# A change to a kernel

A Trainium2 kernel in raw Bass. Each change is traced through the code before it is run; then its result is given, and at the end why.

## The inputs

The reference program's inputs, by name, type and shape:

~~~text
x: float32 [16, 128, 256]
ctx_1024: float32 [16, 128, 256]
g_xattn: float32 [1]
g_ffn: float32 [1]
L0_ffn_router_w: float32 [256, 8]
L0_ffn_w1: float32 [8, 256, 1024]
L0_ffn_b1: float32 [8, 1024]
L0_ffn_w2: float32 [8, 1024, 256]
L0_ffn_b2: float32 [8, 256]
~~~

## The kernel

This version passes the check below. Parts that the changes do not touch are left out, as marked.

~~~python
import math
from contextlib import ExitStack
import numpy as np
import concourse.bass as bass
from concourse import mybir
ALU = mybir.AluOpType
ACT = mybir.ActivationFunctionType
AX = mybir.AxisListType
F32 = mybir.dt.float32
BF16 = mybir.dt.bfloat16
I32 = mybir.dt.int32
U32 = mybir.dt.uint32
P = 128
B, S, D = 16, 128, 256
HEADS, HD = 16, 16
E, H, TOPK = 8, 1024, 2
TOKENS = B * S
DC = D // P
HC = H // P
ROWS = 2 * P
# ... lines 21 to 26 stand in the diff
IDENT = 4 * D
CAUSAL = IDENT + P
IOTA = CAUSAL + P
TOKEN1 = IOTA + P
SPARE1 = TOKEN1 + B
BELOW8 = SPARE1 + 1
NCONST = BELOW8 + E
IDENT_B, BEFORE_B, ONES_B, NCONST_B = 0, P, 2 * P, 3 * P
def constants():
    half = HD // 2
    base = (np.arange(0, HD, 2, dtype=np.float32) + np.float32(0.4 * HD)) / np.float32(1.4 * HD)
    pos = np.arange(S, dtype=np.float64)
    scale = base.astype(np.float64)[None, :] ** (pos / 512.0)[:, None]
    freq = (1.0 / 10000.0 ** (np.arange(half, dtype=np.float32) / np.float32(half))).astype(np.float32)
    angle = (pos[:, None].astype(np.float32) * freq[None, :]).astype(np.float64)
    gamma = (1.0 - np.exp(np.linspace(math.log(1 / 32), math.log(1 / 512), HEADS))).astype(np.float32)
    decay = gamma.astype(np.float64)[None, :] ** pos[:, None]
    c = np.zeros((P, NCONST), np.float32)
    for at_cos, at_sin, factor in ((CQ, SQ, decay[:, :, None] * scale[:, None, :]),
                                   (CK, SK, 1 / (decay[:, :, None] * scale[:, None, :]))):
# ... lines 47 to 51 left out
    c[:, CAUSAL:CAUSAL + P] = np.triu(np.ones((P, P)))
    c[:, IOTA:IOTA + P] = np.arange(P)
    c[:, TOKEN1:TOKEN1 + B] = 1 + np.arange(P)[:, None] + P * np.arange(B)
    c[:, SPARE1] = 1 + TOKENS + np.arange(P)
# ... lines 56 to 61 left out
def swapped(ap):
    return ap.rearrange("p (a b) -> p a b", b=2)[:, :, ::-1]
def pairs(ap):
    return ap.rearrange("p (a b) -> p a b", b=2)
def build(nc, x, ctx, gates, router_w, w1, b1, w2, b2, const, const_b, out):
    with ExitStack() as stack:
        def sb(name, shape, dt):
            return stack.enter_context(nc.sbuf_tensor(name, shape, dt))
        def psum(name, shape, dt=F32):
            return stack.enter_context(nc.psum_tensor(name, shape, dt))
        def sem(name):
            return stack.enter_context(nc.semaphore(name))
        def sem2(name):
            return [sem(f"{name}{par}") for par in range(2)]
        x_rows = x.rearrange("b s d -> (b s) d")
        ctx_rows = ctx.rearrange("b s d -> (b s) d")
        w1_rows = w1.rearrange("e d h -> (e d) h")
        w2_rows = w2.rearrange("e h d -> (e h) d")
        normed_dram = nc.dram_tensor("normed_rows", [TOKENS, 2 * D], BF16, kind="Internal").ap()
        cst = sb("cst", [P, NCONST], F32)
        cstb = sb("cstb", [P, NCONST_B], BF16)
        gate = sb("gate", [P, 2], F32)
        minus_half = sb("minus_half", [P, 1], F32)
        rw = sb("rw", [P, DC, E], F32)
        b1c = sb("b1c", [P, E * HC], F32)
        zero_rows = sb("zero_rows", [P, D], F32)
        w1s = sb("w1s", [P, E * 2 * DC * H], BF16)
        w2s = sb("w2s", [P, E * 2 * HC * D], BF16)
        raw = sb("raw", [P, 4 * H], F32)
        raw1 = [raw[:, par * H:(par + 1) * H] for par in range(2)]
# ... lines 92 to 100 stand in the diff
        rstd1 = sb("rstd1", [P, 1], F32)
        rotary = sb("rotary", [P, 5 * D], F32)
        xn, turn, kturn, qrot, krot = (rotary[:, n * D:(n + 1) * D] for n in range(5))
        ksplit = sb("ksplit", [P, HEADS, 2, HD], BF16)
        qhi = sb("qhi", [P, HEADS, 2, HD], BF16)
        qlo = sb("qlo", [P, HEADS, 2, HD], BF16)
        kqT = sb("kqT", [P, 3, 4, P], BF16)
# ... lines 108 to 120 stand in the diff
        ties = sb("ties", [P, B * E], F32)
        first = sb("first", [P, B], F32)
        best = sb("best", [P, TOPK, B], F32)
        onehot = sb("onehot", [P, TOPK, B, E], F32)
        chosen = sb("chosen", [P, B + 1, E], BF16)
        count_i = sb("count_i", [P, E], I32)
# ... lines 127 to 145 left out
        slot_gate = table[:, 1, :]
# ... lines 147 to 150 left out
        gather_now = [[sb(f"gather_now{p}{half}", [P, 1], I32) for half in range(2)] for p in range(2)]
        scatter_now = [sb(f"scatter_now{half}", [P, 1], I32) for half in range(2)]
        tile_ge = sb("tile_ge", [1, TCOLS, E], F32)
        tile_exp = sb("tile_exp", [1, TCOLS], F32)
        tile_expert = sb("tile_expert", [1, TCOLS], I32)
        rows_in = [seq_in[:, 2 * p * D:2 * (p + 1) * D].bitcast(BF16).rearrange("p (h d) -> p h d", h=2)
                   for p in range(2)]
        rowsT = [rotary[:, 2 * p * D:2 * (p + 1) * D].bitcast(BF16).rearrange("p (s c n) -> p s c n", s=2, c=DC)
                 for p in range(2)]
        gelu_even = sb("gelu_even", [P, 2, HC, ROWS], BF16)
# ... lines 161 to 174 stand in the diff
        t_ps = bank[4][:, :].bitcast(BF16)
        y_ps = [bank[5], bank[6]]
        const_in, gates_in, b2_in = sem("const_in"), sem("gates_in"), sem("b2_in")
# ... lines 178 to 184 stand in the diff
        kqT_made, kqT_ok, qlT_ok = sem("kqT_made"), sem("kqT_ok"), sem("qlT_ok")
        score_made = sem("score_made")
        s0_ok, copied, selected = sem("s0_ok"), sem("copied"), sem("selected")
        pv_made, x1_ok = sem("pv_made"), sem("x1_ok")
        x1_out, x2_out = sem2("x1_out"), sem2("x2_out")
        stats2_ok, mean2_ok, veps2_ok, rstd2_ok = sem("stats2_ok"), sem("mean2_ok"), sem("veps2_ok"), sem("rstd2_ok")
        x2n_ok, x2hi_ok, x2lo_ok = sem("x2n_ok"), sem("x2hi_ok"), sem("x2lo_ok")
        x2T_made, x2T_ok, logit_made, logit_ok = sem("x2T_made"), sem("x2T_ok"), sem("logit_made"), sem("logit_ok")
        w1hi_ok, w1lo_ok, w2hi_ok, w2lo_ok = sem("w1hi_ok"), sem("w1lo_ok"), sem("w2hi_ok"), sem("w2lo_ok")
        route_step, chosen_ok, rank_made = sem("route_step"), sem("chosen_ok"), sem("rank_made")
        gap_ok, ratio_ok = sem("gap_ok"), sem("ratio_ok")
        hot_ok, hot_used = sem("hot_ok"), sem("hot_used")
        experts_ok, slots_ok = sem("experts_ok"), sem("slots_ok")
        gathered, scattered = sem2("gathered"), sem2("scattered")
        gather_set, scatter_set = sem("gather_set"), sem("scatter_set")
        rowsT_made, rowsT_ok = sem("rowsT_made"), sem("rowsT_ok")
# ... lines 201 to 220 stand in the diff
            eng.wait_ge(const_in, 48)
# ... lines 222 to 229 stand in the diff
            with eng.Fori(1, TILES // 2 - 1) as i:
                step(2 * i, i, 0)
                step(2 * i + 1, i, 1)
            for t in range(TILES - 3, TILES):
# ... lines 234 to 269 stand in the diff
            sp.wait_ge(scattered[0], 16 * TILES)
            sp.wait_ge(scattered[1], 16 * TILES)
        @block.gpsimd
        def _(pool):
# ... lines 274 to 299 stand in the diff
                                     gather_row[:, bass.ds(2 * t + half, 1)]).then_inc(gather_set, 1)
                    own(pool, gather_set, 2 * t + half + 1)
                    pool.indirect_dma_start(
                        out=rows_in[par][:, half, :], out_offset=None, in_=normed_dram,
                        in_offset=bass.IndirectOffsetOnAxis(ap=gather_now[par][half][:, :], axis=0),
                        bounds_check=TOKENS - 1).then_inc(gathered[par], 16)
            pool.wait_ge(slots_ok, 2)
            for par in range(2):
                pool.wait_ge(x2_out[par], 16 * (B // 2))
                pool.wait_ge(x1_out[par], 16 * (B // 2))
# ... lines 310 to 314 left out
            def tile(t, k, par):
                if not (isinstance(t, int) and t >= TILES - 3):
                    pool.wait_ge(rowsT_made, t + 2)
                    gather(*following(t + 2, k + 1, par))
                for half in range(2):
                    pool.tensor_copy(scatter_now[half][:, :],
                                     scatter_row[:, bass.ds(2 * t + half, 1)]).then_inc(scatter_set, 1)
                    own(pool, scatter_set, 2 * t + half + 1)
                    pool.wait_ge(yout_ok, 2 * t + half + 1)
# ... lines 324 to 330 stand in the diff
        def _(act):
            act.wait_ge(gates_in, 16)
            nc.scalar.activation(gate[:, :], gate[:, :], ACT.Tanh).then_inc(gates_ready, 1)
            act.wait_ge(halves_in, 16)
# ... lines 335 to 375 stand in the diff
            act.wait_ge(w1lo_ok, B)
            act.wait_ge(w2lo_ok, B)
            def tile(t, k, par):
                e = act.value_load(tile_expert[0:1, bass.ds(t, 1)], min_val=0, max_val=E - 1)
                for pair in range(4):
                    act.wait_ge(h_made, 4 * t + pair + 1)
                    if not is_first(t):
                        act.wait_ge(glo_ok, 4 * t + pair - 3)
                    for c in (2 * pair, 2 * pair + 1):
                        last = nc.scalar.activation(act32[:, c * ROWS:(c + 1) * ROWS],
                                                    h_ps[pair][:, c % 2 * ROWS:(c % 2 + 1) * ROWS],
                                                    ACT.Gelu, bias=b1c[:, bass.ds(e * HC + c, 1)])
                    last.then_inc(gelu_ok, 1)
            over_tiles(act, tile)
        @block.vector
# ... lines 391 to 468 stand in the diff
                steps += 1
                ins.then_inc(route_step, 1)
                dve.wait_ge(route_step, steps)
            def by_sequence(ap):
                return ap.rearrange("p (b e) -> p b e", e=E)
            def over_experts(ap):
                return ap.unsqueeze(2).to_broadcast([P, B, E])
            below8 = cst[:, BELOW8:BELOW8 + E].unsqueeze(1).to_broadcast([P, B, E])
            dve.wait_ge(logit_ok, B)
            for choice in range(TOPK):
                left = logits if choice == 0 else others
# ... lines 480 to 482 left out
                then(nc.vector.tensor_tensor(by_sequence(ties[:, :]), by_sequence(ties[:, :]), below8, ALU.mult))
# ... lines 484 to 486 left out
                if choice == 0:
                    then(nc.vector.scalar_tensor_tensor(
                        out=others[:, :], in0=onehot[:, 0, :, :].rearrange("p b e -> p (b e)"), scalar=-3e38,
                        in1=logits[:, :], op0=ALU.mult, op1=ALU.add))
            nc.vector.tensor_tensor(gap[:, :], best[:, 1, :], best[:, 0, :], ALU.subtract).then_inc(gap_ok, 1)
            nc.vector.memset(chosen[:, B, :], 0.0).then_inc(chosen_ok, 1)
            nc.vector.tensor_tensor(chosen[:, 0:B, :], onehot[:, 0, :, :], onehot[:, 1, :, :],
                                    ALU.add).then_inc(chosen_ok, 1)
            dve.wait_ge(ratio_ok, 1)
            then(nc.vector.tensor_scalar(total[:, :], ratio[:, :], 1.0, None, ALU.add))
            then(nc.vector.reciprocal(inverse[:, :], total[:, :]))
            then(nc.vector.tensor_scalar(weight[:, 0:B], inverse[:, :], gate[:, 1:2], None, ALU.mult))
            then(nc.vector.tensor_tensor(weight[:, B:2 * B], weight[:, 0:B], ratio[:, :], ALU.mult))
            dve.wait_ge(rank_made, 1)
            then(nc.vector.tensor_scalar(count_i[:, :], rank_ps[:, B * E:(B + 1) * E], float(ROWS - 1), None, ALU.add))
            then(nc.vector.tensor_scalar(tiles_i[:, :], count_i[:, :], 8, None, ALU.arith_shift_right))
            then(nc.vector.tensor_copy(tiles_f[:, :], tiles_i[:, :]))
            then(nc.vector.tensor_tensor_scan(ends[:, :], tiles_f[:, :], tiles_f[:, :], 0.0, ALU.add, ALU.bypass))
            then(nc.vector.tensor_tensor(starts[:, :], ends[:, :], tiles_f[:, :], ALU.subtract))
            then(nc.vector.tensor_tensor(
                tile_ge[:, :, :], cst[0:1, IOTA:IOTA + TCOLS].unsqueeze(2).to_broadcast([1, TCOLS, E]),
                ends[0:1, :].unsqueeze(1).to_broadcast([1, TCOLS, E]), ALU.is_ge))
            then(nc.vector.tensor_reduce(tile_exp[:, :], tile_ge[:, :, :], AX.X, ALU.add))
            nc.vector.tensor_scalar(tile_expert[:, :], tile_exp[:, :], float(E - 1), None,
                                    ALU.min).then_inc(experts_ok, 1)
            then(nc.vector.tensor_scalar(starts[:, :], starts[:, :], float(ROWS), None, ALU.mult))
# ... lines 513 to 522 left out
            then(nc.vector.scalar_tensor_tensor(out=lane_f[:, :], in0=tile_f[:, :], scalar=-float(P),
                                                in1=slots[:, :], op0=ALU.mult, op1=ALU.add))
            def hot(pair, seq, n):
                nc.vector.tensor_scalar(lane_hot[n][:, :], cst[:, IOTA:IOTA + P], lane_f[:, bass.ds(pair, 1)],
                                        None, ALU.is_equal).then_inc(hot_ok, 1)
                nc.vector.tensor_scalar(tile_hot[n][:, 0, :], cst[:, IOTA:IOTA + TCOLS],
                                        tile_f[:, bass.ds(pair, 1)], cst[:, bass.ds(TOKEN1 + seq, 1)],
                                        ALU.is_equal, ALU.mult).then_inc(hot_ok, 1)
                nc.vector.tensor_scalar(tile_hot[n][:, 1, :], cst[:, IOTA:IOTA + TCOLS],
                                        tile_f[:, bass.ds(pair, 1)], weight[:, bass.ds(pair, 1)],
                                        ALU.is_equal, ALU.mult).then_inc(hot_ok, 1)
            for n in range(HOT):
                hot(n, n, n)
            for choice in range(TOPK):
                with dve.Fori(0 if choice else 1, B // HOT) as i:
# ... lines 538 to 542 left out
            then(nc.vector.tensor_scalar(row_less1[:, :], table[:, 0, :], -1.0, None, ALU.add))
            then(nc.vector.tensor_scalar(empty[:, :], table[:, 0, :], 0.0, cst[:, SPARE1:SPARE1 + 1],
                                         ALU.is_equal, ALU.mult))
            nc.vector.tensor_scalar(gather_row[:, :], row_less1[:, :], 0.0, None, ALU.max).then_inc(slots_ok, 1)
            nc.vector.tensor_tensor(scatter_row[:, :], row_less1[:, :], empty[:, :], ALU.add).then_inc(slots_ok, 1)
# ... lines 548 to 553 left out
            def split(t, par, pair):
# ... lines 555 to 559 left out
                nc.vector.tensor_tensor(glo[par][:, c, :], piece, ghi[par][:, c, :],
                                        ALU.subtract).then_inc(glo_ok, 1)
            def weigh(t):
                e = dve.value_load(tile_expert[0:1, bass.ds(t, 1)], min_val=0, max_val=E - 1)
                if not is_first(t):
# ... lines 565 to 577 stand in the diff
                    split(t, par, pair)
                    if pair == 2 and not (isinstance(t, int) and t == TILES - 1):
                        rows_transposed(*following(t, k, par))
                if not is_first(t):
                    weigh(t - 1)
            over_tiles(dve, tile)
            weigh(TILES - 1)
        @block.tensor
        def _(pe):
# ... lines 587 to 664 stand in the diff
                                 chosen[:, 0:B + 1 - ahead, :].rearrange("p b e -> p (b e)"),
                                 start=(ahead == 1), stop=False, skip_group_check=True)
            last = nc.tensor.matmul(rank_ps[:, 0:(B + 1) * E], cstb[:, BEFORE_B:BEFORE_B + P],
                                    chosen[:, :, :].rearrange("p b e -> p (b e)"),
                                    start=False, stop=True, skip_group_check=True)
            last.then_inc(rank_made, 1)
            def invert(pair, n, first, last):
                pe.wait_ge(hot_ok, 3 * (pair + 1))
                nc.tensor.matmul(table_ps[:, 0:2 * TCOLS], lane_hot[n][:, :],
                                 tile_hot[n][:, :, :].rearrange("p a b -> p (a b)"),
                                 start=first, stop=last).then_inc(hot_used, 1)
            for n in range(HOT):
                invert(n, n, n == 0, False)
            with pe.Fori(1, TOPK * B // HOT - 1) as i:
# ... lines 679 to 682 left out
            def transpose_rows(t, k, par):
                pe.wait_ge(gathered[par], 32 * (k + 1))
                pe.wait_ge(rowsT_ok, t)
                for n in range(4):
                    for half in range(2):
                        at = n * ROWS + half * P
                        last = nc.tensor.transpose(t_ps[:, at:at + P], rows_in[par][:, half, n * P:(n + 1) * P],
                                                   identity_b)
                last.then_inc(rowsT_made, 1)
            def hidden(t, k, par, e):
                pe.wait_ge(rowsT_ok, t + 1)
                for c in range(HC):
                    if c % 2 == 0 and not is_first(t):
                        pe.wait_ge(gelu_ok, 4 * t - 3 + c // 2)
                    n = 0
                    for wpart, xpart in ((0, 0), (0, 1), (1, 0)):
                        for d in range(DC):
                            last = nc.tensor.matmul(
                                h_ps[c // 2][:, c % 2 * ROWS:(c % 2 + 1) * ROWS],
                                w1s[:, bass.ds(e * (2 * DC * H) + (wpart * DC + d) * H + c * P, P)],
                                rowsT[par][:, xpart, d, :], start=(n == 0), stop=(n == 3 * DC - 1))
                            n += 1
                    if c % 2 == 1:
                        last.then_inc(h_made, 1)
            def output(t, k, par, e):
                if not is_first(t):
                    pe.wait_ge(ysum_ok, 2 * t)
                for c in range(HC):
                    if c % 2 == 0:
                        pe.wait_ge(glo_ok, 4 * t + c // 2 + 1)
                    for half in range(2):
                        rows = slice(half * P, (half + 1) * P)
                        for gpart, wpart in ((ghi, 0), (glo, 0), (ghi, 1)):
                            last = nc.tensor.matmul(
# ... lines 717 to 719 left out
                last.then_inc(y_made, 1)
            pe.wait_ge(experts_ok, 1)
            pe.wait_ge(w1lo_ok, B)
            pe.wait_ge(w2lo_ok, B)
# ... lines 724 to 757 left out
~~~

## The check

Each version is built for the chip and then run in the instruction-level simulator with its race detector on. The run must end, and the outputs must be finite and agree with the reference within bounds. A version can fail by a data race, a semaphore race, a deadlock, NaN or inf, wrong values, a read of memory that it has not written, or a refusal by the build. The simulator fills memory that was never written with NaN and refuses most reads of bytes that still belong to an earlier tile.

## Change 1, to the kernel above

~~~diff
--- before.py
+++ after.py
@@ -21,6 +21,7 @@
 TILES = TOKENS * TOPK // ROWS + E - 1
 TCOLS = 2 * TILES + 2
 EPS = 1e-5
+SLOTS = 4
 HOT = 4
 SPARE = P
 CQ, SQ, CK, SK = 0, D, 2 * D, 3 * D
@@ -92,9 +93,9 @@
         raw2 = [raw[:, (2 + par) * H:(3 + par) * H] for par in range(2)]
         b2bc = raw[:, 0:E * D]
         act32 = raw[:, E * D:E * D + HC * ROWS]
-        seq_in = sb("seq_in", [P, 4 * D], F32)
-        xin = [seq_in[:, p * D:(p + 1) * D] for p in range(2)]
-        cin = [seq_in[:, (2 + p) * D:(3 + p) * D] for p in range(2)]
+        seq_in = sb("seq_in", [P, 2 * SLOTS * D], F32)
+        xin = [seq_in[:, s * D:(s + 1) * D] for s in range(SLOTS)]
+        cin = [seq_in[:, (SLOTS + s) * D:(SLOTS + s + 1) * D] for s in range(SLOTS)]
         stats = sb("stats", [P, 6], F32)
         mean1 = sb("mean1", [P, 2], F32)
         veps1 = sb("veps1", [P, 1], F32)
@@ -108,13 +109,12 @@
         masked = sb("masked", [P, 4 * 4 * P], F32)
         smask = [masked[:, 4 * j * P:4 * (j + 1) * P].rearrange("p (g n) -> p g n", g=4) for j in range(4)]
         halves = masked[:, 0:NCONST_B]
-        x1 = [sb(f"x1_{p}", [P, D], F32) for p in range(2)]
         stats2 = sb("stats2", [P, 6], F32)
         mean2 = sb("mean2", [P, 2], F32)
         veps2 = sb("veps2", [P, 1], F32)
         rstd2 = sb("rstd2", [P, 1], F32)
         x2n = sb("x2n", [P, D], F32)
-        x2split = [sb(f"x2split{p}", [P, 2 * D], BF16) for p in range(2)]
+        x2split = [sb(f"x2split{s}", [P, 2 * D], BF16) for s in range(SLOTS)]
         x2T = sb("x2T", [P, DC, P], F32)
         logits = sb("logits", [P, B * E], F32)
         others = sb("others", [P, B * E], F32)
@@ -161,14 +161,15 @@
         gelu_odd = masked[:, :].bitcast(BF16).rearrange("p (s c n) -> p s c n", s=2, c=HC)
         ghi = [gelu_even[:, 0, :, :], gelu_odd[:, 0, :, :]]
         glo = [gelu_even[:, 1, :, :], gelu_odd[:, 1, :, :]]
-        ysum = [sb(f"ysum{half}", [P, D], F32) for half in range(2)]
-        yout = [sb(f"yout{half}", [P, D], F32) for half in range(2)]
+        ysum = [cin[half] for half in range(2)]
+        yout = [cin[2 + half] for half in range(2)]
         bank = [psum(f"bank{n}", [P, 512]) for n in range(8)]
         sc_ps = bank[0:4]
         kq_ps = bank[4][:, :].bitcast(BF16)
         ql_ps = bank[5][:, :].bitcast(BF16)
         o_ps = bank[6]
         r_ps = bank[7]
+        logit_ps = [bank[6][:, D + p * E:D + (p + 1) * E] for p in range(2)]
         rank_ps = bank[0]
         table_ps = bank[1]
         h_ps = bank[0:4]
@@ -178,7 +179,7 @@
         zeros_set, zeros_out = sem("zeros_set"), sem("zeros_out")
         half_set, gates_ready, halves_ok = sem("half_set"), sem("gates_ready"), sem("halves_ok")
         halves_in = sem("halves_in")
-        xc_in, raw_in = sem2("xc_in"), sem2("raw_in")
+        xc_in, raw_in = [sem(f"xc_in{s}") for s in range(SLOTS)], sem2("raw_in")
         stats1_ok, mean1_ok, veps1_ok, rstd1_ok = sem("stats1_ok"), sem("mean1_ok"), sem("veps1_ok"), sem("rstd1_ok")
         kterms, krot_ok, khi_ok, k_ok = sem("kterms"), sem("krot_ok"), sem("khi_ok"), sem("k_ok")
         xn_ok, qterms, qrot_ok, qhi_ok, q_ok = sem("xn_ok"), sem("qterms"), sem("qrot_ok"), sem("qhi_ok"), sem("q_ok")
@@ -201,20 +202,28 @@
         h_made, gelu_ok, ghi_ok, glo_ok = sem("h_made"), sem("gelu_ok"), sem("ghi_ok"), sem("glo_ok")
         y_made, ysum_ok, yout_ok = sem("y_made"), sem("ysum_ok"), sem("yout_ok")
         block = stack.enter_context(nc.Block())
-        def over_sequences(eng, step):
-            step(0, 0, 0)
-            step(1, 0, 1)
-            with eng.Fori(1, B // 2 - 1) as i:
-                step(2 * i, i, 0)
-                step(2 * i + 1, i, 1)
-            step(B - 2, B // 2 - 1, 0)
-            step(B - 1, B // 2 - 1, 1)
+        def over_sequences(step):
+            def run(eng):
+                for n in range(-2, 2):
+                    step(0, n)
+                with eng.Fori(0, B // SLOTS - 1) as i:
+                    for n in range(2, 2 + SLOTS):
+                        step(i, n)
+                for n in range(B - 2, B + 2):
+                    step(0, n)
+            return run
+        def real(i, n):
+            return not isinstance(i, int) or 0 <= n < B
+        def num(i, n):
+            return SLOTS * i + n
+        def half_num(i, n):
+            return SLOTS // 2 * i + n // 2
         def following(t, k, par):
             return t + 1, (k + 1 if par else k), 1 - par
-        def w1_at(t, k, par):
-            return k * (2 * DC * H) + par * H
-        def w2_at(t, k, par):
-            return k * (2 * HC * D) + par * H
+        def w1_at(i, n):
+            return half_num(i, n) * (2 * DC * H) + n % 2 * H
+        def w2_at(i, n):
+            return half_num(i, n) * (2 * HC * D) + n % 2 * H
         def own(eng, sem, value):
             if not isinstance(value, int):
                 value = eng.lower_val(value)
@@ -222,8 +231,6 @@
             eng.wait_ge(sem, value)
         def is_first(t):
             return isinstance(t, int) and t == 0
-        def is_last(t):
-            return isinstance(t, int) and t == B - 1
         def over_tiles(eng, step):
             step(0, 0, 0)
             step(1, 0, 1)
@@ -234,36 +241,47 @@
                 step(t, t // 2, t % 2)
         @block.sync
         def _(sp):
-            def load_seq(t, k, par):
-                sp.dma_start(xin[par][:, :], x_rows[bass.ds(t * P, P), :]).then_inc(xc_in[par], 16)
-                sp.dma_start(cin[par][:, :], ctx_rows[bass.ds(t * P, P), :]).then_inc(xc_in[par], 16)
-            def load_raw(t, k, par):
-                sp.dma_start(raw1[par], w1_rows[bass.ds(t * P, P), :]).then_inc(raw_in[par], 16)
-                sp.dma_start(raw2[par].rearrange("p (c d) -> p c d", c=4),
-                             w2_rows[bass.ds(t * 4 * P, 4 * P), :].rearrange("(c p) d -> p c d", p=P)
-                             ).then_inc(raw_in[par], 16)
-            load_seq(0, 0, 0)
+            def load_seq(i, n):
+                rows = bass.ds(num(i, n) * P, P)
+                sp.dma_start(xin[n % SLOTS], x_rows[rows, :]).then_inc(xc_in[n % SLOTS], 16)
+                sp.dma_start(cin[n % SLOTS], ctx_rows[rows, :]).then_inc(xc_in[n % SLOTS], 16)
+            def load_raw(i, n):
+                sp.dma_start(raw1[n % 2], w1_rows[bass.ds(num(i, n) * P, P), :]).then_inc(raw_in[n % 2], 16)
+                sp.dma_start(raw2[n % 2].rearrange("p (c d) -> p c d", c=4),
+                             w2_rows[bass.ds(num(i, n) * 4 * P, 4 * P), :].rearrange("(c p) d -> p c d", p=P)
+                             ).then_inc(raw_in[n % 2], 16)
+            load_seq(0, 0)
             sp.dma_start(cst[:, :], const).then_inc(const_in, 16)
             sp.dma_start(halves[:, :], const_b).then_inc(halves_in, 16)
             sp.dma_start(gate[:, :], gates.to_broadcast([P, 2])).then_inc(gates_in, 16)
             sp.dma_start(rw[:, :, :], router_w.rearrange("(c p) e -> p c e", p=P)).then_inc(const_in, 16)
             sp.dma_start(b1c[:, :], b1).then_inc(const_in, 16)
-            load_seq(1, 0, 1)
-            load_raw(0, 0, 0)
-            load_raw(1, 0, 1)
+            load_seq(0, 1)
+            load_raw(0, 0)
+            load_seq(0, 2)
+            load_raw(0, 1)
+            load_seq(0, 3)
             sp.wait_ge(zeros_set, 1)
             sp.dma_start(out[TOKENS:TOKENS + SPARE, :], zero_rows[:, :]).then_inc(zeros_out, 16)
-            def step(t, k, par):
-                sp.wait_ge(x1_ok, t + 1)
-                sp.dma_start(out[bass.ds(t * P, P), :], x1[par][:, :]).then_inc(x1_out[par], 16)
-                if not (isinstance(t, int) and t >= B - 2):
-                    load_seq(t + 2, k + 1, par)
-                    sp.wait_ge(w1lo_ok, t + 1)
-                    sp.wait_ge(w2lo_ok, t + 1)
-                    load_raw(t + 2, k + 1, par)
-                sp.wait_ge(x2lo_ok, t + 1)
-                sp.dma_start(normed_dram[bass.ds(t * P, P), :], x2split[par][:, :]).then_inc(x2_out[par], 16)
-            over_sequences(sp, step)
+            def step(i, n):
+                if real(i, n - 2) and real(i, n + 2):
+                    sp.wait_ge(x2n_ok, num(i, n - 1))
+                    sp.wait_ge(x1_out[n % 2], 16 * half_num(i, n))
+                    load_seq(i, n + 2)
+                if real(i, n - 1):
+                    sp.wait_ge(x1_ok, num(i, n))
+                    sp.dma_start(out[bass.ds(num(i, n - 1) * P, P), :],
+                                 xin[(n - 1) % SLOTS]).then_inc(x1_out[(n - 1) % 2], 16)
+                    if real(i, n - 2):
+                        sp.wait_ge(x2_out[n % 2], 16 * half_num(i, n))
+                    if real(i, n + 1):
+                        sp.wait_ge(w1lo_ok, num(i, n))
+                        sp.wait_ge(w2lo_ok, num(i, n))
+                        load_raw(i, n + 1)
+                    sp.wait_ge(x2lo_ok, num(i, n))
+                    sp.dma_start(normed_dram[bass.ds(num(i, n - 1) * P, P), :],
+                                 x2split[(n - 1) % SLOTS][:, :]).then_inc(x2_out[(n - 1) % 2], 16)
+            over_sequences(step)(sp)
             sp.wait_ge(w1lo_ok, B)
             sp.wait_ge(w2lo_ok, B)
             sp.dma_start(b2bc, b2.to_broadcast([P, E * D])).then_inc(b2_in, 16)
@@ -274,26 +292,28 @@
             pool.memset(zero_rows[:, :], 0.0).then_inc(zeros_set, 1)
             pool.memset(minus_half[:, :], -0.5).then_inc(half_set, 1)
             pool.wait_ge(half_set, 1)
-            def inverse_root(t, mean, mean_ok, veps, veps_ok, rstd, rstd_ok):
-                own(pool, mean_ok, t + 1)
+            def inverse_root(count, mean, mean_ok, veps, veps_ok, rstd, rstd_ok):
+                own(pool, mean_ok, count)
                 pool.tensor_scalar(veps[:, :], mean[:, 1:2], EPS, None, ALU.add).then_inc(veps_ok, 1)
-                pool.wait_ge(veps_ok, t + 1)
+                pool.wait_ge(veps_ok, count)
                 pool.tensor_tensor(rstd[:, :], veps[:, :], minus_half[:, :], ALU.pow).then_inc(rstd_ok, 1)
-            inverse_root(0, mean1, mean1_ok, veps1, veps1_ok, rstd1, rstd1_ok)
-            def step(t, k, par):
-                if not is_last(t):
-                    inverse_root(t + 1, mean1, mean1_ok, veps1, veps1_ok, rstd1, rstd1_ok)
-                for j in range(1, 4):
-                    own(pool, copied, 3 * t + j)
-                    pool.affine_select(out=smask[j][:, :, :], in_=smask[j][:, :, :], compare_op=ALU.is_ge,
-                                       fill=0.0, base=0, pattern=[[0, 4], [1, P]],
-                                       channel_multiplier=-1).then_inc(selected, 1)
-                pool.wait_ge(w2hi_ok, t + 1)
-                at = w2_at(t, k, par)
-                pool.tensor_tensor(w2s[:, bass.ds(at + HC * D, H)], raw2[par], w2s[:, bass.ds(at, H)],
-                                   ALU.subtract).then_inc(w2lo_ok, 1)
-                inverse_root(t, mean2, mean2_ok, veps2, veps2_ok, rstd2, rstd2_ok)
-            over_sequences(pool, step)
+            def step(i, n):
+                if real(i, n - 1):
+                    inverse_root(num(i, n), mean2, mean2_ok, veps2, veps2_ok, rstd2, rstd2_ok)
+                if real(i, n):
+                    for j in range(1, 4):
+                        own(pool, copied, 3 * num(i, n) + j)
+                        pool.affine_select(out=smask[j], in_=smask[j], compare_op=ALU.is_ge,
+                                           fill=0.0, base=0, pattern=[[0, 4], [1, P]],
+                                           channel_multiplier=-1).then_inc(selected, 1)
+                if real(i, n + 2):
+                    inverse_root(num(i, n + 3), mean1, mean1_ok, veps1, veps1_ok, rstd1, rstd1_ok)
+                if real(i, n):
+                    pool.wait_ge(w2hi_ok, num(i, n + 1))
+                    at = w2_at(i, n)
+                    pool.tensor_tensor(w2s[:, bass.ds(at + HC * D, H)], raw2[n % 2], w2s[:, bass.ds(at, H)],
+                                       ALU.subtract).then_inc(w2lo_ok, 1)
+            over_sequences(step)(pool)
             def gather(t, k, par):
                 for half in range(2):
                     pool.tensor_copy(gather_now[par][half][:, :],
@@ -324,7 +344,7 @@
                     own(pool, scattered[1 - half], 16 * (t + half))
                     pool.indirect_dma_start(
                         out=out, out_offset=bass.IndirectOffsetOnAxis(ap=scatter_now[half][:, :], axis=0),
-                        in_=yout[half][:, :], in_offset=None, bounds_check=TOKENS + SPARE - 1,
+                        in_=yout[half], in_offset=None, bounds_check=TOKENS + SPARE - 1,
                         compute_op=ALU.add).then_inc(scattered[half], 16)
             over_tiles(pool, tile)
         @block.scalar
@@ -335,41 +355,37 @@
             nc.scalar.copy(cstb[:, :], halves[:, :]).then_inc(halves_ok, 1)
             def heads(ap):
                 return ap.rearrange("p (h d) -> p h d", d=HD)
-            def split_kq(t, k, par):
-                act.wait_ge(kqT_made, 2 * t)
-                act.wait_ge(krot_ok, t + 1)
-                nc.scalar.copy(ksplit[:, :, 0, :], heads(krot[:, :])).then_inc(khi_ok, 1)
-                act.wait_ge(qrot_ok, t + 1)
-                nc.scalar.copy(qhi[:, :, :, :],
-                               heads(qrot[:, :]).unsqueeze(2).to_broadcast([P, HEADS, 2, HD])).then_inc(qhi_ok, 1)
-            def evacuate(t, k, par):
-                act.wait_ge(kqT_made, 2 * (t + 1))
-                nc.scalar.copy(kqT[:, 2, :, :], ql_ps[:, 0:4 * P]).then_inc(qlT_ok, 1)
-            split_kq(0, 0, 0)
-            evacuate(0, 0, 0)
-            def step(t, k, par):
-                for j in range(1, 4):
-                    act.wait_ge(score_made, 4 * t + j + 1)
-                    if not is_first(t):
-                        act.wait_ge(pv_made, 4 * t + j - 3)
-                    nc.scalar.copy(smask[j][:, :, :], sc_ps[j][:, :]).then_inc(copied, 1)
-                if not is_first(t):
-                    transposed_norm(t - 1)
-                if not is_last(t):
-                    split_kq(*following(t, k, par))
-                act.wait_ge(raw_in[par], 32 * (k + 1))
-                nc.scalar.copy(w2s[:, bass.ds(w2_at(t, k, par), H)], raw2[par]).then_inc(w2hi_ok, 1)
-                nc.scalar.copy(w1s[:, bass.ds(w1_at(t, k, par), H)], raw1[par]).then_inc(w1hi_ok, 1)
-                if not is_last(t):
-                    evacuate(*following(t, k, par))
-                act.wait_ge(x2n_ok, t + 1)
-                act.wait_ge(x2_out[par], 16 * k)
-                nc.scalar.copy(x2split[par][:, 0:D], x2n[:, :]).then_inc(x2hi_ok, 1)
-            def transposed_norm(t):
-                act.wait_ge(x2T_made, t + 1)
-                nc.scalar.copy(x2T[:, :, :], r_ps[:, 0:D]).then_inc(x2T_ok, 1)
-            over_sequences(act, step)
-            transposed_norm(B - 1)
+            def step(i, n):
+                if real(i, n):
+                    for j in range(1, 4):
+                        act.wait_ge(score_made, 4 * num(i, n) + j + 1)
+                        if real(i, n - 1):
+                            act.wait_ge(pv_made, 4 * num(i, n) + j - 3)
+                        nc.scalar.copy(smask[j], sc_ps[j][:, :]).then_inc(copied, 1)
+                if real(i, n - 2):
+                    act.wait_ge(x2T_made, num(i, n - 1))
+                    nc.scalar.copy(x2T[:, :, :], r_ps[:, 0:D]).then_inc(x2T_ok, 1)
+                if real(i, n + 1):
+                    act.wait_ge(kqT_made, 2 * num(i, n + 1) + 1)
+                    nc.scalar.copy(kqT[:, 0:2, :, :], kq_ps[:, 0:8 * P]).then_inc(kqT_ok, 1)
+                    act.wait_ge(kqT_made, 2 * num(i, n + 2))
+                    nc.scalar.copy(kqT[:, 2, :, :], ql_ps[:, 0:4 * P]).then_inc(qlT_ok, 1)
+                if real(i, n):
+                    act.wait_ge(raw_in[n % 2], 32 * (half_num(i, n) + 1))
+                    nc.scalar.copy(w2s[:, bass.ds(w2_at(i, n), H)], raw2[n % 2]).then_inc(w2hi_ok, 1)
+                if real(i, n + 2):
+                    act.wait_ge(krot_ok, num(i, n + 3))
+                    nc.scalar.copy(ksplit[:, :, 0, :], heads(krot)).then_inc(khi_ok, 1)
+                if real(i, n):
+                    nc.scalar.copy(w1s[:, bass.ds(w1_at(i, n), H)], raw1[n % 2]).then_inc(w1hi_ok, 1)
+                if real(i, n - 1):
+                    act.wait_ge(x2n_ok, num(i, n))
+                    nc.scalar.copy(x2split[(n - 1) % SLOTS][:, 0:D], x2n[:, :]).then_inc(x2hi_ok, 1)
+                if real(i, n + 2):
+                    act.wait_ge(qrot_ok, num(i, n + 3))
+                    nc.scalar.copy(qhi[:, :, :, :],
+                                   heads(qrot).unsqueeze(2).to_broadcast([P, HEADS, 2, HD])).then_inc(qhi_ok, 1)
+            over_sequences(step)(act)
             act.wait_ge(gap_ok, 1)
             nc.scalar.activation(ratio[:, :], gap[:, :], ACT.Exp).then_inc(ratio_ok, 1)
             act.wait_ge(experts_ok, 1)
@@ -391,78 +407,81 @@
         def _(dve):
             dve.wait_ge(const_in, 48)
             dve.wait_ge(gates_ready, 1)
-            def statistics(t, data, stat, stat_ok, mean, mean_ok):
+            def statistics(count, data, stat, stat_ok, mean, mean_ok):
                 nc.vector.bn_stats(stat[:, :], data).then_inc(stat_ok, 1)
-                own(dve, stat_ok, t + 1)
+                own(dve, stat_ok, count)
                 nc.vector.bn_aggr(mean[:, :], stat[:, :]).then_inc(mean_ok, 1)
             def heads(ap):
                 return ap.rearrange("p (h d) -> p h d", d=HD)
-            def prepare_k(t, k, par):
-                dve.wait_ge(xc_in[par], 32 * (k + 1))
-                statistics(t, xin[par][:, :], stats, stats1_ok, mean1, mean1_ok)
-                dve.wait_ge(khi_ok, t)
-                nc.vector.tensor_tensor(krot[:, :], cin[par][:, :], cst[:, CK:CK + D], ALU.mult).then_inc(kterms, 1)
-                nc.vector.tensor_tensor(pairs(kturn[:, :]), swapped(cin[par][:, :]), pairs(cst[:, SK:SK + D]),
+            def prepare_k(i, n):
+                s = n % SLOTS
+                dve.wait_ge(xc_in[s], 32 * (i + n // SLOTS + 1))
+                statistics(num(i, n + 1), xin[s], stats, stats1_ok, mean1, mean1_ok)
+                nc.vector.tensor_tensor(krot, cin[s], cst[:, CK:CK + D], ALU.mult).then_inc(kterms, 1)
+                nc.vector.tensor_tensor(pairs(kturn), swapped(cin[s]), pairs(cst[:, SK:SK + D]),
                                         ALU.mult).then_inc(kterms, 1)
-                dve.wait_ge(kterms, 2 * (t + 1))
-                nc.vector.tensor_tensor(krot[:, :], krot[:, :], kturn[:, :], ALU.add).then_inc(krot_ok, 1)
-            def prepare_q(t, k, par):
-                dve.wait_ge(rstd1_ok, t + 1)
-                nc.vector.tensor_scalar(xn[:, :], xin[par][:, :], mean1[:, 0:1], rstd1[:, 0:1],
+                dve.wait_ge(kterms, 2 * num(i, n + 1))
+                nc.vector.tensor_tensor(krot, krot, kturn, ALU.add).then_inc(krot_ok, 1)
+            def prepare_q(i, n):
+                s = n % SLOTS
+                dve.wait_ge(rstd1_ok, num(i, n + 1))
+                nc.vector.tensor_scalar(xn, xin[s], mean1[:, 0:1], rstd1[:, 0:1],
                                         ALU.subtract, ALU.mult).then_inc(xn_ok, 1)
-                dve.wait_ge(xn_ok, t + 1)
-                nc.vector.tensor_tensor(qrot[:, :], xn[:, :], cst[:, CQ:CQ + D], ALU.mult).then_inc(qterms, 1)
-                nc.vector.tensor_tensor(pairs(turn[:, :]), swapped(xn[:, :]), pairs(cst[:, SQ:SQ + D]),
+                dve.wait_ge(xn_ok, num(i, n + 1))
+                nc.vector.tensor_tensor(qrot, xn, cst[:, CQ:CQ + D], ALU.mult).then_inc(qterms, 1)
+                nc.vector.tensor_tensor(pairs(turn), swapped(xn), pairs(cst[:, SQ:SQ + D]),
                                         ALU.mult).then_inc(qterms, 1)
-                dve.wait_ge(qterms, 2 * (t + 1))
-                nc.vector.tensor_tensor(qrot[:, :], qrot[:, :], turn[:, :], ALU.add).then_inc(qrot_ok, 1)
-                dve.wait_ge(khi_ok, t + 1)
-                nc.vector.tensor_tensor(ksplit[:, :, 1, :], heads(krot[:, :]), ksplit[:, :, 0, :],
+                dve.wait_ge(qterms, 2 * num(i, n + 1))
+                nc.vector.tensor_tensor(qrot, qrot, turn, ALU.add).then_inc(qrot_ok, 1)
+            def split_kq(i, n):
+                dve.wait_ge(khi_ok, num(i, n + 1))
+                nc.vector.tensor_tensor(ksplit[:, :, 1, :], heads(krot), ksplit[:, :, 0, :],
                                         ALU.subtract).then_inc(k_ok, 1)
-                dve.wait_ge(qhi_ok, t + 1)
-                nc.vector.tensor_tensor(qlo[:, :, :, :],
-                                        heads(qrot[:, :]).unsqueeze(2).to_broadcast([P, HEADS, 2, HD]),
+                dve.wait_ge(qhi_ok, num(i, n + 1))
+                nc.vector.tensor_tensor(qlo[:, :, :, :], heads(qrot).unsqueeze(2).to_broadcast([P, HEADS, 2, HD]),
                                         qhi[:, :, :, :], ALU.subtract).then_inc(q_ok, 1)
-            def evacuate(t, k, par):
-                dve.wait_ge(kqT_made, 2 * t + 1)
-                nc.vector.tensor_copy(kqT[:, 0:2, :, :], kq_ps[:, 0:8 * P]).then_inc(kqT_ok, 1)
-            def keep_logits(t):
-                dve.wait_ge(logit_made, t + 1)
-                nc.vector.tensor_copy(logits[:, bass.ds(t * E, E)], r_ps[:, D:D + E]).then_inc(logit_ok, 1)
-            prepare_k(0, 0, 0)
-            prepare_q(0, 0, 0)
-            evacuate(0, 0, 0)
-            def step(t, k, par):
-                if not is_last(t):
-                    prepare_k(*following(t, k, par))
-                dve.wait_ge(score_made, 4 * t + 1)
-                nc.vector.tensor_tensor(smask[0][:, :, :], sc_ps[0][:, :].rearrange("p (g n) -> p g n", g=4),
-                                        cst[:, CAUSAL:CAUSAL + P].unsqueeze(1).to_broadcast([P, 4, P]),
-                                        ALU.mult).then_inc(s0_ok, 1)
-                if not is_last(t):
-                    prepare_q(*following(t, k, par))
-                    evacuate(*following(t, k, par))
-                if not is_first(t):
-                    keep_logits(t - 1)
-                dve.wait_ge(pv_made, 4 * (t + 1))
-                dve.wait_ge(x1_out[par], 16 * k)
-                nc.vector.scalar_tensor_tensor(out=x1[par][:, :], in0=o_ps[:, 0:D], scalar=gate[:, 0:1],
-                                               in1=xin[par][:, :], op0=ALU.mult, op1=ALU.add).then_inc(x1_ok, 1)
-                dve.wait_ge(x1_ok, t + 1)
-                statistics(t, x1[par][:, :], stats2, stats2_ok, mean2, mean2_ok)
-                dve.wait_ge(w1hi_ok, t + 1)
-                at = w1_at(t, k, par)
-                nc.vector.tensor_tensor(w1s[:, bass.ds(at + DC * H, H)], raw1[par], w1s[:, bass.ds(at, H)],
-                                        ALU.subtract).then_inc(w1lo_ok, 1)
-                dve.wait_ge(rstd2_ok, t + 1)
-                dve.wait_ge(x2T_made, t)
-                nc.vector.tensor_scalar(x2n[:, :], x1[par][:, :], mean2[:, 0:1], rstd2[:, 0:1],
-                                        ALU.subtract, ALU.mult).then_inc(x2n_ok, 1)
-                dve.wait_ge(x2hi_ok, t + 1)
-                nc.vector.tensor_tensor(x2split[par][:, D:2 * D], x2n[:, :], x2split[par][:, 0:D],
-                                        ALU.subtract).then_inc(x2lo_ok, 1)
-            over_sequences(dve, step)
-            keep_logits(B - 1)
+            def step(i, n):
+                if real(i, n):
+                    dve.wait_ge(score_made, 4 * num(i, n) + 1)
+                    if real(i, n - 1):
+                        dve.wait_ge(pv_made, 4 * num(i, n) - 3)
+                    nc.vector.tensor_tensor(smask[0], sc_ps[0][:, :].rearrange("p (g n) -> p g n", g=4),
+                                            cst[:, CAUSAL:CAUSAL + P].unsqueeze(1).to_broadcast([P, 4, P]),
+                                            ALU.mult).then_inc(s0_ok, 1)
+                last = (n - 1) % SLOTS
+                if real(i, n - 1):
+                    dve.wait_ge(pv_made, 4 * num(i, n))
+                    nc.vector.scalar_tensor_tensor(out=xin[last], in0=o_ps[:, 0:D], scalar=gate[:, 0:1],
+                                                   in1=xin[last], op0=ALU.mult, op1=ALU.add).then_inc(x1_ok, 1)
+                if real(i, n + 2):
+                    prepare_k(i, n + 2)
+                if real(i, n - 1):
+                    dve.wait_ge(x1_ok, num(i, n))
+                    statistics(num(i, n), xin[last], stats2, stats2_ok, mean2, mean2_ok)
+                if real(i, n + 2):
+                    prepare_q(i, n + 2)
+                if real(i, n - 1):
+                    dve.wait_ge(rstd2_ok, num(i, n))
+                    if real(i, n - 2):
+                        dve.wait_ge(x2T_made, num(i, n - 1))
+                    nc.vector.tensor_scalar(x2n[:, :], xin[last], mean2[:, 0:1], rstd2[:, 0:1],
+                                            ALU.subtract, ALU.mult).then_inc(x2n_ok, 1)
+                if real(i, n):
+                    dve.wait_ge(w1hi_ok, num(i, n + 1))
+                    at = w1_at(i, n)
+                    nc.vector.tensor_tensor(w1s[:, bass.ds(at + DC * H, H)], raw1[n % 2], w1s[:, bass.ds(at, H)],
+                                            ALU.subtract).then_inc(w1lo_ok, 1)
+                if real(i, n - 1):
+                    dve.wait_ge(x2hi_ok, num(i, n))
+                    nc.vector.tensor_tensor(x2split[last][:, D:2 * D], x2n[:, :], x2split[last][:, 0:D],
+                                            ALU.subtract).then_inc(x2lo_ok, 1)
+                if real(i, n + 2):
+                    split_kq(i, n + 2)
+                if real(i, n - 2):
+                    dve.wait_ge(logit_made, num(i, n - 1))
+                    nc.vector.tensor_copy(logits[:, bass.ds(num(i, n - 2) * E, E)],
+                                          logit_ps[n % 2]).then_inc(logit_ok, 1)
+            over_sequences(step)(dve)
             steps = 0
             def then(ins):
                 nonlocal steps
@@ -565,13 +584,13 @@
                     dve.wait_ge(yout_ok, 2 * t)
                 dve.wait_ge(y_made, t + 1)
                 for half in range(2):
-                    nc.vector.tensor_tensor(ysum[half][:, :], y_ps[half][:, 0:D], b2bc[:, bass.ds(e * D, D)],
+                    nc.vector.tensor_tensor(ysum[half], y_ps[half][:, 0:D], b2bc[:, bass.ds(e * D, D)],
                                             ALU.add).then_inc(ysum_ok, 1)
                 for half in range(2):
                     dve.wait_ge(ysum_ok, 2 * t + half + 1)
                     if not is_first(t):
                         dve.wait_ge(scattered[half], 16 * t)
-                    nc.vector.tensor_scalar(yout[half][:, :], ysum[half][:, :], slot_gate[:, bass.ds(2 * t + half, 1)],
+                    nc.vector.tensor_scalar(yout[half], ysum[half], slot_gate[:, bass.ds(2 * t + half, 1)],
                                             None, ALU.mult).then_inc(yout_ok, 1)
             def tile(t, k, par):
                 for pair in range(4):
@@ -587,78 +606,81 @@
             pe.wait_ge(const_in, 48)
             pe.wait_ge(halves_ok, 1)
             identity_b = cstb[:, IDENT_B:IDENT_B + P]
-            def transpose_kq(t, k, par):
-                pe.wait_ge(kqT_ok, t)
-                pe.wait_ge(k_ok, t + 1)
-                pe.wait_ge(q_ok, t + 1)
-                for g in range(4):
-                    nc.tensor.transpose(kq_ps[:, g * P:(g + 1) * P],
-                                        ksplit[:, 4 * g:4 * g + 4, :, :].rearrange("p h s d -> p (h s d)"), identity_b)
-                for g in range(4):
-                    last = nc.tensor.transpose(kq_ps[:, (4 + g) * P:(5 + g) * P],
-                                               qhi[:, 4 * g:4 * g + 4, :, :].rearrange("p h s d -> p (h s d)"),
-                                               identity_b)
+            def transpose_kq(i, n):
+                if real(i, n - 1):
+                    pe.wait_ge(kqT_ok, num(i, n))
+                pe.wait_ge(k_ok, num(i, n + 1))
+                pe.wait_ge(q_ok, num(i, n + 1))
+                for source, at in ((ksplit, 0), (qhi, 4)):
+                    for g in range(4):
+                        last = nc.tensor.transpose(kq_ps[:, (at + g) * P:(at + g + 1) * P],
+                                                   source[:, 4 * g:4 * g + 4, :, :].rearrange("p h s d -> p (h s d)"),
+                                                   identity_b)
                 last.then_inc(kqT_made, 1)
-                pe.wait_ge(qlT_ok, t)
+                if real(i, n - 1):
+                    pe.wait_ge(qlT_ok, num(i, n))
                 for g in range(4):
                     last = nc.tensor.transpose(ql_ps[:, g * P:(g + 1) * P],
                                                qlo[:, 4 * g:4 * g + 4, :, :].rearrange("p h s d -> p (h s d)"),
                                                identity_b)
                 last.then_inc(kqT_made, 1)
-            def scores(t):
+            def scores(i, n):
+                t = num(i, n)
                 pe.wait_ge(kqT_ok, t + 1)
                 pe.wait_ge(qlT_ok, t + 1)
                 for j in range(4):
                     rows = slice(32 * j, 32 * j + 32)
-                    if j == 0:
-                        pe.wait_ge(s0_ok, t)
-                    elif not is_first(t):
-                        pe.wait_ge(copied, 3 * t + j - 3)
+                    if real(i, n - 1):
+                        if j == 0:
+                            pe.wait_ge(s0_ok, t)
+                        else:
+                            pe.wait_ge(copied, 3 * t + j - 3)
                     for g in range(4):
                         to = sc_ps[j][:, g * P:(g + 1) * P]
                         nc.tensor.matmul(to, kqT[rows, 0, g, :], kqT[rows, 1, g, :], start=True, stop=False)
                         last = nc.tensor.matmul(to, kqT[rows, 0, g, :], kqT[rows, 2, g, :], start=False, stop=True)
                     last.then_inc(score_made, 1)
-            def values(t, par, j):
+            def values(i, n, j):
+                t = num(i, n)
                 if j == 0:
                     pe.wait_ge(s0_ok, t + 1)
-                    pe.wait_ge(x1_ok, t)
+                    if real(i, n - 1):
+                        pe.wait_ge(x1_ok, t)
                 else:
                     pe.wait_ge(selected, 3 * t + j)
                 for g in range(4):
                     h = 4 * g + j
                     last = nc.tensor.matmul(o_ps[:, h * HD:(h + 1) * HD], smask[j][:, g, :],
-                                            cin[par][:, h * HD:(h + 1) * HD], start=True, stop=True)
+                                            cin[n % SLOTS][:, h * HD:(h + 1) * HD], start=True, stop=True)
                 last.then_inc(pv_made, 1)
-            def transpose_normed(t):
-                pe.wait_ge(x2n_ok, t + 1)
-                pe.wait_ge(logit_ok, t)
+            def transpose_normed(i, n):
+                pe.wait_ge(x2n_ok, num(i, n + 1))
                 for d in range(DC):
                     last = nc.tensor.transpose(r_ps[:, d * P:(d + 1) * P], x2n[:, d * P:(d + 1) * P],
                                                cst[:, IDENT:IDENT + P])
                 last.then_inc(x2T_made, 1)
-            def router(t):
-                pe.wait_ge(x2T_ok, t + 1)
+            def router(i, n):
+                pe.wait_ge(x2T_ok, num(i, n + 1))
                 for d in range(DC):
-                    last = nc.tensor.matmul(r_ps[:, D:D + E], x2T[:, d, :], rw[:, d, :],
+                    last = nc.tensor.matmul(logit_ps[n % 2], x2T[:, d, :], rw[:, d, :],
                                             start=(d == 0), stop=(d == DC - 1))
                 last.then_inc(logit_made, 1)
-            transpose_kq(0, 0, 0)
-            def step(t, k, par):
-                scores(t)
-                if not is_first(t):
-                    transpose_normed(t - 1)
-                values(t, par, 0)
-                if not is_first(t):
-                    router(t - 1)
-                values(t, par, 1)
-                if not is_last(t):
-                    transpose_kq(*following(t, k, par))
-                values(t, par, 2)
-                values(t, par, 3)
-            over_sequences(pe, step)
-            transpose_normed(B - 1)
-            router(B - 1)
+            def step(i, n):
+                if real(i, n):
+                    scores(i, n)
+                if real(i, n - 2):
+                    transpose_normed(i, n - 2)
+                if real(i, n + 1):
+                    transpose_kq(i, n + 1)
+                if real(i, n):
+                    values(i, n, 0)
+                    values(i, n, 1)
+                if real(i, n - 2):
+                    router(i, n - 2)
+                if real(i, n):
+                    values(i, n, 2)
+                    values(i, n, 3)
+            over_sequences(step)(pe)
             pe.wait_ge(chosen_ok, 2)
             for ahead in range(1, B + 1):
                 nc.tensor.matmul(rank_ps[:, ahead * E:(B + 1) * E], cstb[:, ONES_B:ONES_B + P],
~~~

### Trace

1. The hunks in order.
 - `SLOTS = 4` is added. `seq_in` grows to 8·D columns, with `xin[0..3]` first and `cin[0..3]` after.
 - `x1` goes; x1 is written into `xin`. `x2split` has four slots.
 - `ysum` and `yout` alias `cin[0..3]`. `logit_ps` is bank 6, columns 256–263 and 264–271.
 - `xc_in` has four semaphores. `over_sequences` runs n = -2..1, then 4i+n = 2..13, then 14..17.
 - Sync, Pool, ACT, DVE and PE steps are rewritten as a skewed pipeline. ACT takes over the `kqT[:, 0:2]` copy. The waits on `khi_ok` in `prepare_k`, `x2_out` on ACT, `x1_out` on DVE and `logit_ok` on PE are gone.

2. Space. Per partition, `seq_in` adds 4096 bytes, `x1` returns 2048, `x2split` adds 2048, and `ysum` with `yout` return 4096. The net is zero.

3. Loop and counts. `Fori(0, 3)` gives i = 0, 1, 2, so sequences 2..13 have no gap. In `prepare_k(i, n + 2)` at n = 5, i = 2, the sequence is 15, slot 7 % 4 = 3, and the wait is 32·(2+1+1) = 128, the fourth load of slot 3. `w1_at` uses 2i + n//2, the old k. These agree.

4. May `load_seq(n+2)` overwrite sequence n-2 too early? At n = 2 it waits `x2n_ok` 1 and `x1_out[0]` 16. The x2n of sequence 0 follows its x1, which follows all its `pv_made`, so the `cin[0]` and `xin[0]` readers are finished and the store has landed. In the tail, stores of 12 and 14 may share `x1_out[0]` in flight, but the remaining wait is for the full 16·8. No intermediate value is consumed.

5. Is `x2split` reused before its DMA is done? Sequence 4 is written on ACT at n = 5 after `x2n_ok` 5. DVE reaches that after `prepare_k(7)`, whose load Sync issues at n = 5, after its n = 2 wait `x2_out[0]` ≥ 16 for sequence 0. The removed ACT wait is covered.

6. The `khi_ok` wait removed from `prepare_k`. At n = -1, `krot` is overwritten after `split_kq(0)` at n = -2, which contains `dve.wait_ge(khi_ok, num(i, n + 1))` and a wait on `qhi_ok`. That covers both `krot` and `qrot`. ACT rewrites `ksplit` only after `kqT_made` 2(n+1)+1, and `qhi` after 2(n+2). `smask[0]` gains `pv_made` 4n-3.

7. Can the steps deadlock? At a middle n = 4, PE scores use `kqT_ok` 5 and `qlT_ok` 5 from ACT step 3, and `transpose_normed(2)` uses `x2n_ok` 3 from DVE step 3.
 - DVE computes x1 of 3, `prepare_k(6)`, then stats2; Pool answers mean2, selects on ACT's copies, then answers mean1 for `prepare_q(6)`.
 - DVE then needs `x2T_made` 3 from PE step 4, and `w1hi_ok` 5 from ACT, whose own waits include `krot_ok` 7 and `kqT_made` 11 and 12, all reached earlier.
 - Sync issues load 6 before waiting on `x2lo_ok` 4. Prologue and tail skip terms by `real`. No cycle appears.

8. Aliases in the expert phase. `rows_in` covers columns 0..4D, exactly `xin`; Pool waits for all `x1_out` and `x2_out` first. `ysum` and `yout` lie in `cin`, whose last readers, PE's `values`, precede every expert matmul. `yout` is rewritten after `scattered[half]`. Nothing overlaps here.

9. Accumulation in bank 6. `router` issues start=True and then start=False with no other matmul between them. Each `values` matmul is start and stop in one; its clearing touches the bank's bits and not the logits' data, as the Trainium skill's PSUM page says. The sums hold.

10. Is the logit read ordered with PE's other writes to bank 6? At step n, PE runs `router(i, n - 2)` and then `values(i, n, 2)` and `values(i, n, 3)`, which write `o_ps`, also bank 6, on all 128 partitions. DVE at the end of step n waits `logit_made` n-1 and copies `logit_ps[n % 2]`.
 - For n = 2: router(0) raises `logit_made` to 1, which admits the DVE read. PE's next wait is `selected` ≥ 8, then 9, raised by Pool from ACT's copies of the scores. Neither follows from the DVE logit copy.
 - In the other direction, DVE's waits in step 2 reach `pv_made` 8, which covers sequence 1; `pv_made` 11 and 12 are not waited for before the copy.
 So a PE write and a DVE read of the same bank and quadrants are unordered. The PSUM page says this pair raises a collision even on disjoint columns, and asks for guarding by bank × quadrant. The old code kept logits in bank 7 and had `pe.wait_ge(logit_ok, t)` before its next write there.

11. Does `x1_ok` close it? `values(n+1, 0)` waits `x1_ok` n+1, which DVE raises after step n's logit copy. That orders the next sequence's writes only. `values(n, 2)` and `values(n, 3)` remain open.

12. The tail has a second case. At n = 16 `values` is skipped, so `router(14)` has no `x1_ok` wait. It follows `x2T_ok` 15, while DVE reads `o_ps` for x1 of sequence 15 after `pv_made` 64. The two meet in bank 6 unordered. The columns differ: 256–263 against 0–255. By bytes, the two logit buffers do not clash, since logits of 13 use the other half.

13. Weighing. Counts, slots and aliases close, and no byte is shared without an order. What remains is bank 6: step 10 on every sequence from 0 to 13, and step 12 once in the tail. Both are missing orders whatever the timing, although the DVE copy may often come late enough to miss the writes. A detector that works by bank should report a conflict first in step 10; one that compares only bytes would let the version through. The forecast is a data race of the PSUM bank kind, with real doubt over that granularity.

Verdict before the run: it fails with a data race (chance of passing: 42 in 100).

### Result

The version failed with a data race.

~~~text
PsumBankConflict: PSUM bank conflict (core 0): DVE READ(bank6) and the earlier PE WRITE(bank6) both use PSUM bank 6, partitions 0-31, and nothing orders them: the earlier instruction is PE instruction #196 and engine DVE is only synchronized with PE instructions through #188.
Prior Instruction I-3161 :  PE Matmult out=[dt.float32@bank6_set+240:[[512, 128], [1, 16]]] in=[dt.float32@seq_in_set+1776:[[2048, 128], [1, 16]], dt.float32@masked_set+1920:[[2048, 128], [1, 128]]] start_tensor_calc=True stop_tensor_calc=True tile_size=(128, 128) tile_position=(0, 0)  update:S[pv_made]++1
Current Instruction I-1950 : DVE TensorCopy out=[dt.float32@logits_set:R[DVE_tmp_1955][[128, 128], [1, 8]]] in=[dt.float32@bank6_set+256:[[512, 128], [1, 8]]]  update:S[logit_ok]++1
~~~

## Trying a fix

Step 10 found this fault at n = 2. PE #196 is the last matmul of `values(i, 2, 3)`: column 240, `cin[2]`. The DVE copy reads column 256 knowing PE only through #188, router(0)'s last matmul. Bank 7 with the `logit_ok` wait restored also cures step 12.

~~~diff
--- before.py
+++ after.py
@@ -170,5 +170,5 @@
         o_ps = bank[6]
         r_ps = bank[7]
-        logit_ps = [bank[6][:, D + p * E:D + (p + 1) * E] for p in range(2)]
+        logit_ps = [bank[7][:, D + p * E:D + (p + 1) * E] for p in range(2)]
         rank_ps = bank[0]
         table_ps = bank[1]
@@ -656,4 +656,6 @@
             def transpose_normed(i, n):
                 pe.wait_ge(x2n_ok, num(i, n + 1))
+                if real(i, n - 1):
+                    pe.wait_ge(logit_ok, num(i, n))
                 for d in range(DC):
                     last = nc.tensor.transpose(r_ps[:, d * P:(d + 1) * P], x2n[:, d * P:(d + 1) * P],
~~~

In bank 7, `router` follows ACT's read through `x2T_ok`, DVE's read follows `logit_made`, and the next transpose now follows that read. The wait at step n+1 needs only DVE's step n, whose inputs PE supplies by its own step n, so no cycle appears. The first loop pass waits for 0, which is harmless; the tail waits for 14 and 15. Bank 6 keeps only `o_ps`, guarded by `x1_ok`. A race hidden until now is the main risk. Chance of passing: 88 in 100.

The patched version passed the check.

The run confirms that moving the logits and restoring the wait together suffice; neither hunk was tested alone, and the patched version was not run on a chip. It cures the fault. It restores an order: `transpose_normed` now waits for DVE's previous logit copy. That wait is for 0, 1, 2 and 3 in the first loop pass and for 12 to 15 in the tail. "Bank 6 keeps only `o_ps`" is false: `y_ps` also uses it. Staying in bank 6 with PE's order as it is could be done with `logit_ok` before `values(i, n, 2)` and further tail waits (not run).

## Why change 1 failed

The rule, from the Trainium skill's PSUM page: TensorE writing and VectorE reading one bank and quadrant at once collide, even on disjoint columns. Before the change, `values` wrote bank 6 and the logit copy read bank 7, and `pe.wait_ge(logit_ok, t)` put that copy before PE's next write to bank 7. The change put both in bank 6 with no wait between the copy and `values(i, n, 2)`.

A chip would be exposed too if the accesses overlap: the page reports `PSUM_COLLISION` and wrong reads.

The trace in hindsight. Step 10 decided it.

Step 13 undercounts: "step 12 once in the tail". The tail has two more unordered bank 6 pairs: `router(14)` against the copy of 13's logits, and `router(15)` against the copy of 14's. Each time `x2n_ok` (15, then 16) is raised before that step's copy. None was run separately.

Step 12's pair, `router(14)` against the x1 read of 15, is gone in the patched version, since the logits leave bank 6.

The result settles step 13's doubt: the checker judges by bank, because columns 240–255 and 256–263 are disjoint.

To carry over. When a change moves a small PSUM result into a bank another matmul stream uses, list every PE write to that bank after the result's increment, and find the wait that orders each with the reader, by bank and quadrant rather than by columns. Do the same for the result's own writes against every read of that bank, as in step 12.
